# Per-unit softmax normalisation moved from GpSimd to the Vector engine, with the Vector engine's row-maximum schedule rearranged around it

A Trainium2 kernel in raw Bass, reviewed for correctness before it was run.

## The reference

~~~python
import numpy as np
import jax
import jax.numpy as jnp
def _softmax(x, axis=-1):
    return jax.nn.softmax(x, axis=axis)
def _gelu(x):
    return jax.nn.gelu(x, approximate=True)
def _silu(x):
    return jax.nn.silu(x)
def _sigmoid(x):
    return jax.nn.sigmoid(x)
def _layernorm(x, axis=-1, eps=1e-05):
    m = jnp.mean(x, axis=axis, keepdims=True)
    v = jnp.var(x, axis=axis, keepdims=True)
    return (x - m) / jnp.sqrt(v + eps)
def _scatter_add(tgt, idx, src, axis=0):
    return tgt.at[idx].add(src)
def _segment_sum(src, seg, n):
    return jax.ops.segment_sum(src, seg, n)
kernel_name = 'mk_xattn_ffn_d1_seqx_r2_d97cf2'
def setup_inputs(seed: int=0):
    np.random.seed(seed)
    _w = jnp.asarray
    def _rec_inputs():
        import jax
        import jax.numpy as jnp
        _rk = jax.random.key(seed)
        x = -0.0005207 + 1.001 * jax.random.normal(jax.random.fold_in(_rk, 1), (8, 1024, 512), jnp.float32)
        _lenS = 1024 - jax.random.randint(jax.random.fold_in(_rk, 7), (8,), 0, max(1, 1024 // 4) + 1, jnp.int32)
        _lenS2 = 2048 - jax.random.randint(jax.random.fold_in(_rk, 8), (8,), 0, max(1, 2048 // 4) + 1, jnp.int32)
        _ctx_1024P = jax.random.normal(jax.random.fold_in(_rk, 11), (8, 16, 512), jnp.float32)
        _ctx_1024c = jax.random.dirichlet(jax.random.fold_in(_rk, 511), 0.3 * jnp.ones((16,), jnp.float32), (8, 2048))
        _ctx_1024t = jnp.einsum('bsk,bkd->bsd', _ctx_1024c, _ctx_1024P)
        _ctx_1024t = _ctx_1024t * jax.lax.rsqrt(jnp.mean(jnp.square(_ctx_1024t)) + 1e-12) * 0.953939
        ctx_1024 = 2.81802e-05 + 1.00001 * (_ctx_1024t + 0.3 * jax.random.normal(jax.random.fold_in(_rk, 611), (8, 2048, 512), jnp.float32))
        _validS = jnp.arange(1024)[None, :] < _lenS[:, None]
        _validS2 = jnp.arange(2048)[None, :] < _lenS2[:, None]
        _causal = jnp.tril(jnp.ones((1024, 1024), dtype=bool))
        mask_BxS2_bf1 = jnp.ones((8, 2048), dtype=bool)
        return (x, ctx_1024, mask_BxS2_bf1)
    x, ctx_1024, mask_BxS2_bf1 = _rec_inputs()
    def _L0_xattn_setup():
        import jax, jax.numpy as jnp
        import numpy as np
        EMB = 512
        HEADS = 16
        HEAD_DIM = EMB // HEADS
        EPS = 1e-05
        def _layer_norm(x, gamma, beta):
            m = jnp.mean(x, axis=-1, keepdims=True)
            v = jnp.mean(jnp.square(x - m), axis=-1, keepdims=True)
            return (x - m) / jnp.sqrt(v + EPS) * gamma + beta
        key = jax.random.key(seed)
        ks = jax.random.split(key, 8)
        B, Tx, Tc = (2, 512, 4096)
        scale = 1.0 / np.sqrt(EMB)
        return {'x': jax.random.normal(ks[0], (B, Tx, EMB), dtype=jnp.float32), 'context': jax.random.normal(ks[1], (B, Tc, EMB), dtype=jnp.float32), 'context_mask': jnp.ones((B, Tc), dtype=bool), 'Wq': jax.random.normal(ks[2], (EMB, EMB), dtype=jnp.float32) * scale, 'Wk': jax.random.normal(ks[3], (EMB, EMB), dtype=jnp.float32) * scale, 'Wv': jax.random.normal(ks[4], (EMB, EMB), dtype=jnp.float32) * scale, 'Wo': jax.random.normal(ks[5], (EMB, EMB), dtype=jnp.float32) * scale, 'bo': jnp.zeros((EMB,), dtype=jnp.float32), 'g1': jnp.ones((EMB,), dtype=jnp.float32), 'b1': jnp.zeros((EMB,), dtype=jnp.float32), 'g2': jnp.ones((EMB,), dtype=jnp.float32), 'b2': jnp.zeros((EMB,), dtype=jnp.float32)}
    _L0_xattn_all = _L0_xattn_setup()
    _L0_xattn_in = {k: v for k, v in _L0_xattn_all.items() if k in ('Wq', 'Wk', 'Wv', 'Wo', 'bo', 'g1', 'b1', 'g2', 'b2')}
    del _L0_xattn_all
    def _L0_ffn_setup():
        import jax, jax.numpy as jnp
        import numpy as np
        BLOCK_SIZE = 32
        FP6_E2M3_MAX = 7.5
        def _build_fp6_e2m3_grid():
            vals = set()
            for bits in range(64):
                s = bits >> 5 & 1
                e = bits >> 3 & 3
                m = bits & 7
                v = m / 8.0 if e == 0 else (1.0 + m / 8.0) * 2.0 ** (e - 1)
                vals.add(-v if s else v)
            return np.array(sorted(vals), dtype=np.float32)
        _GRID = jnp.asarray(_build_fp6_e2m3_grid())
        def _nearest_on_grid(x, grid):
            idx = jnp.clip(jnp.searchsorted(grid, x), 0, grid.shape[0] - 1)
            idx_lo = jnp.maximum(idx - 1, 0)
            v_hi = grid[idx]
            v_lo = grid[idx_lo]
            return jnp.where(jnp.abs(x - v_lo) <= jnp.abs(x - v_hi), v_lo, v_hi)
        def _mx_quantize(t, eps=1e-30):
            rows, K = t.shape
            blocks = t.reshape(rows, K // BLOCK_SIZE, BLOCK_SIZE)
            scales = jnp.maximum(jnp.max(jnp.abs(blocks), axis=-1) / FP6_E2M3_MAX, eps)
            q = _nearest_on_grid(blocks / scales[..., None], _GRID)
            return (q, scales)
        key = jax.random.key(seed)
        k1, k2, k3 = jax.random.split(key, 3)
        x = jax.random.normal(k1, (8, 4096, 512), dtype=jnp.float32)
        weight = jax.random.normal(k2, (512, 512), dtype=jnp.float32) * 0.02
        bias = jax.random.normal(k3, (512,), dtype=jnp.float32) * 0.02
        return {'x': x, 'weight': weight, 'bias': bias}
    _L0_ffn_all = _L0_ffn_setup()
    _L0_ffn_in = {k: v for k, v in _L0_ffn_all.items() if k in ('weight', 'bias')}
    del _L0_ffn_all
    return {'x': x, 'ctx_1024': ctx_1024, 'mask_BxS2_bf1': mask_BxS2_bf1, 'L0_xattn_Wq': _L0_xattn_in['Wq'], 'L0_xattn_Wk': _L0_xattn_in['Wk'], 'L0_xattn_Wv': _L0_xattn_in['Wv'], 'L0_xattn_Wo': _L0_xattn_in['Wo'], 'L0_xattn_bo': _L0_xattn_in['bo'], 'L0_xattn_g1': _L0_xattn_in['g1'], 'L0_xattn_b1': _L0_xattn_in['b1'], 'L0_xattn_g2': _L0_xattn_in['g2'], 'L0_xattn_b2': _L0_xattn_in['b2'], 'L0_ffn_weight': _L0_ffn_in['weight'], 'L0_ffn_bias': _L0_ffn_in['bias']}
def reference(x, ctx_1024, mask_BxS2_bf1, L0_xattn_Wq, L0_xattn_Wk, L0_xattn_Wv, L0_xattn_Wo, L0_xattn_bo, L0_xattn_g1, L0_xattn_b1, L0_xattn_g2, L0_xattn_b2, L0_ffn_weight, L0_ffn_bias):
    import jax
    import jax.numpy as jnp
    def _L0_xattn_ref(x, context, context_mask, Wq, Wk, Wv, Wo, bo, g1, b1, g2, b2):
        import jax, jax.numpy as jnp
        import numpy as np
        EMB = 512
        HEADS = 16
        HEAD_DIM = EMB // HEADS
        EPS = 1e-05
        def _layer_norm(x, gamma, beta):
            m = jnp.mean(x, axis=-1, keepdims=True)
            v = jnp.mean(jnp.square(x - m), axis=-1, keepdims=True)
            return (x - m) / jnp.sqrt(v + EPS) * gamma + beta
        B, Tx, C = x.shape
        Tc = context.shape[1]
        xn = _layer_norm(x, g1, b1)
        cn = _layer_norm(context, g2, b2)
        q = (xn @ Wq.T).reshape(B, Tx, HEADS, HEAD_DIM)
        k = (cn @ Wk.T).reshape(B, Tc, HEADS, HEAD_DIM)
        v = (cn @ Wv.T).reshape(B, Tc, HEADS, HEAD_DIM)
        scores = jnp.einsum('bqhs,bkhs->bhqk', q, k) / np.sqrt(HEAD_DIM)
        scores = jnp.where(context_mask[:, None, None, :], scores, -jnp.inf)
        attn = jax.nn.softmax(scores, axis=-1)
        out = jnp.einsum('bhqk,bkhs->bqhs', attn, v).reshape(B, Tx, C)
        return out @ Wo.T + bo
    def _L0_ffn_ref(x, weight, bias):
        import jax, jax.numpy as jnp
        import numpy as np
        BLOCK_SIZE = 32
        FP6_E2M3_MAX = 7.5
        def _build_fp6_e2m3_grid():
            vals = set()
            for bits in range(64):
                s = bits >> 5 & 1
                e = bits >> 3 & 3
                m = bits & 7
                v = m / 8.0 if e == 0 else (1.0 + m / 8.0) * 2.0 ** (e - 1)
                vals.add(-v if s else v)
            return np.array(sorted(vals), dtype=np.float32)
        _GRID = jnp.asarray(_build_fp6_e2m3_grid())
        def _nearest_on_grid(x, grid):
            idx = jnp.clip(jnp.searchsorted(grid, x), 0, grid.shape[0] - 1)
            idx_lo = jnp.maximum(idx - 1, 0)
            v_hi = grid[idx]
            v_lo = grid[idx_lo]
            return jnp.where(jnp.abs(x - v_lo) <= jnp.abs(x - v_hi), v_lo, v_hi)
        def _mx_quantize(t, eps=1e-30):
            rows, K = t.shape
            blocks = t.reshape(rows, K // BLOCK_SIZE, BLOCK_SIZE)
            scales = jnp.maximum(jnp.max(jnp.abs(blocks), axis=-1) / FP6_E2M3_MAX, eps)
            q = _nearest_on_grid(blocks / scales[..., None], _GRID)
            return (q, scales)
        batch_shape = x.shape[:-1]
        in_features = x.shape[-1]
        x2 = x.astype(jnp.float32).reshape(-1, in_features)
        w2 = weight.astype(jnp.float32)
        xq, xs = _mx_quantize(x2)
        wq, ws = _mx_quantize(w2)
        xd = (xq * xs[..., None]).reshape(x2.shape)
        wd = (wq * ws[..., None]).reshape(w2.shape)
        out = xd @ wd.T + bias
        return out.reshape(*batch_shape, -1)
    x = x + _L0_xattn_ref(_layernorm(x, axis=-1), ctx_1024, mask_BxS2_bf1, L0_xattn_Wq, L0_xattn_Wk, L0_xattn_Wv, L0_xattn_Wo, L0_xattn_bo, L0_xattn_g1, L0_xattn_b1, L0_xattn_g2, L0_xattn_b2)
    x = x + _L0_ffn_ref(_layernorm(x, axis=-1), L0_ffn_weight, L0_ffn_bias)
    return x
_drawn_inputs = setup_inputs
def setup_inputs(seed=0):
    import zlib
    import numpy as np
    out = dict(_drawn_inputs(seed))
    spreads = {'L0_xattn_bo': (0.0, 0.1),
     'L0_xattn_g1': (1.0, 0.2),
     'L0_xattn_b1': (0.0, 0.452),
     'L0_xattn_g2': (1.0, 0.2),
     'L0_xattn_b2': (0.0, 0.1)}
    factors = {'L0_ffn_bias': 3.546}
    for name, (base, spread) in spreads.items():
        noise = np.random.default_rng([zlib.crc32(name.encode()), seed]).standard_normal(out[name].shape)
        drawn = base * np.exp(spread * noise) if base else spread * noise
        out[name] = jnp.asarray(drawn.astype(out[name].dtype))
    for name, factor in factors.items():
        out[name] = (out[name] * factor).astype(out[name].dtype)
    return out
~~~

## The kernel before

This version passed the check below.

~~~python
from contextlib import ExitStack, contextmanager
import concourse.bass as bass
from concourse import mybir
F32, F16, F8, U8 = mybir.dt.float32, mybir.dt.float16, mybir.dt.float8e4, mybir.dt.uint8
ALU, ACT, AX = mybir.AluOpType, mybir.ActivationFunctionType, mybir.AxisListType
P = 128
HALF = 512
EPS = 1e-5
MASK_K = MASK_Q = 60000.0
MAX_SCALE = 256.0
BLOCK = 32
FP6_MAX, SCALE_MIN = 7.5, 1e-30
FP8_STEP = 64.0
def apart(eng, mark):
    eng.sem_inc(mark, 1)
class Chain:
    def __init__(self, eng, sem, mark):
        self.eng, self.sem, self.mark, self.base, self.n = eng, sem, mark, 0, 0
    def did(self, ins):
        ins.then_inc(self.sem, 1)
        self.n += 1
    def settle(self):
        self.eng.wait_ge(self.sem, self.base + self.n)
    def settle_apart(self):
        self.settle()
        apart(self.eng, self.mark)
    @contextmanager
    def loop(self, count, per):
        with self.eng.Fori(0, count) as i:
            base, n = self.base, self.n
            self.base, self.n = base + n + i * per, 0
            yield i
            assert self.n == per, (self.n, per)
            self.base, self.n = base, n + count * per
def build(nc, x, ctx_in, mask, wqT, wkT, wvT, woT, bo, affine_in, w, wb, out):
    B, T, D = x.shape
    C = ctx_in.shape[1]
    H, HD = 16, D // 16
    CC = D // P
    G = H * HD // P
    J = P // HD
    assert (T, C, D, CC, G, J) == (1024, 2048, 512, 4, 4, 4)
    KT = C // P
    NU = 2 * G
    QT = HALF // P
    XCH, CCH = T // HALF, C // HALF
    NCH = XCH + CCH
    qk = lambda f: [("qk", f, i) for i in range(4)]
    vs = lambda f: [("v", f, i) for i in range(4)]
    FRONT = [p for f in range(NCH) for p in qk(f) + (vs(f) if XCH <= f < NCH - 2 else [])] + vs(NCH - 2) + vs(NCH - 1)
    HEAD = [(r, 0) for r in range(16)] + [(r, 1) for r in range(12, 16)]
    AFTER = {("qk", NCH - 2, i): 2 for i in range(4)} | {("qk", NCH - 1, i): 3 for i in range(4)}
    AFTER |= {p: 3 for p in FRONT[-7:-1]} | {FRONT[-1]: 2}
    NB = D // BLOCK
    SCALE = float(HD) ** -0.5
    TT = T // P
    levels = nc.dram_tensor("levels", [2, HALF], F16, kind="Internal").ap()
    mask_dram = nc.dram_tensor("mask_rows", [B, C], F16, kind="Internal").ap()
    nc.disable_value_cache = True
    with ExitStack() as es:
        sb = lambda name, shape, dt: es.enter_context(nc.sbuf_tensor(name, shape, dt))
        sem = lambda name: es.enter_context(nc.semaphore(name))
        KA = sb("keys_stacked", [P, H * C], F16)
        QA = sb("queries_stacked", [P, NU * J * HALF], F16)
        V = sb("values", [P, KT * D], F32)
        WO, WD = (sb(f"w{n}T", [P, CC, D], F32) for n in "od")
        W3 = sb("wkT_wvT_wqT", [P, 3 * CC * D], F32)
        WK, WV, WQ = (W3[:, CC * D * i:CC * D * i + CC * D].rearrange("p (c d) -> p c d", c=CC) for i in range(3))
        R = sb("region", [P, 8192], F32)
        T4 = [R[:, 2048 * i:2048 * i + 2048].rearrange("p (c t) -> p c t", c=CC) for i in range(2)]
        XB = [t.rearrange("p (n d) -> p n d", n=4) for t in (R[:, 4096:6144], V[:, 12 * D:16 * D])]
        KS = R[:, 6144:8192].bitcast(F16).rearrange("p (s g t) -> p s g t", s=2, g=G)
        PR = [R[:, 2048 * i:2048 * i + 2048] for i in range(4)]
        TS = J * HALF
        AO = QA[:, :].bitcast(F32)
        AO_UNIT = J * HALF // 2
        X1 = R[:, 0:4096].rearrange("p (i d) -> p i d", i=TT)
        XD = [V[:, D * i:D * i + D] for i in range(2)]
        XDT = [V[:, D * (2 + i):D * (3 + i)].rearrange("p (c t) -> p c t", c=CC) for i in range(2)]
        RL = sb("row_sums_inverse", [P, HALF], F32)
        Y8 = RL[:, 0:P].bitcast(F8)
        VR = [sb(f"v_tile{i}", [P, P], F32) for i in range(2)]
        bo_all, wb_all = V[:, 4 * D:5 * D], V[:, 5 * D:6 * D]
        ident = sb("ident", [P, P], F32)
        ones = sb("ones", [P, HD], F32)
        zeros = sb("zeros", [HD, P], F16)
        affine = sb("affine", [P, 4, CC], F32)
        stats = sb("stats", [P, 4, 6], F32)
        mv = sb("mean_var", [P, 4, 2], F32)
        ve = sb("var_eps", [P, 4], F32)
        rs = sb("rstd", [P, 4], F32)
        mhalf = sb("minus_half", [P, 4], F32)
        minus1 = sb("minus_one", [P, 1], F32)
        mpart = sb("max_parts", [P, 2, J * QT, 2], F32)
        nmax = sb("minus_max", [P, 2, J * QT], F32)
        mT = [sb(f"max_rows{i}", [J * QT, P], F16) for i in range(2)]
        amax, qscale, inv64, scale64 = (sb(n, [P, NB], F32) for n in ("amax", "qscale", "inv64", "scale64"))
        PS = es.enter_context(nc.psum_tensor("banks", [P, 8, HALF], F32))
        MXB = [PS[:, 0:2, :], PS[:, 2:4, :]]
        STB = [PS[:, 4, :], PS[:, 5, :]]
        OB, LB = PS[:, 6, :], PS[:, 7, :]
        PJB = [OB, LB]
        TURN = PS[0:J * QT, 4, 0:P]
        bank = lambda c: PS[:, c, :]
        s_w = sem("weights_loaded")
        s_wr = sem("projection_weights_loaded")
        s_id = sem("ident_steps")
        s_cst = sem("constants_set")
        s_msk = sem("mask_steps")
        s_mdr = sem("mask_rows_stored")
        s_mk = sem("mask_row_loaded")
        s_x = [sem(f"tokens_loaded{i}") for i in range(2)]
        s_ve = sem("variance_ready")
        s_rs = sem("rstd_ready")
        s_nx = sem("tokens_normalised")
        s_tp = sem("transposed")
        s_te = sem("transposed_copied")
        s_pj = sem("projected")
        s_k1 = sem("high_part_written")
        s_k2 = sem("low_part_written")
        s_vv = sem("values_written")
        s_kd = sem("stacked_rows_stored")
        s_mxf = sem("max_scores_made")
        s_mxd = sem("max_scores_reduced")
        s_nm = sem("maxima_ready")
        s_mt = sem("maxima_transposed")
        s_mc = sem("maxima_copied")
        s_mr = sem("maxima_row_stored")
        s_st = sem("scores_made")
        s_ex = sem("exponentials_made")
        s_pv = sem("pv_steps_done")
        s_pr = sem("exponentials_paired")
        s_cb = sem("pairs_added")
        s_on = sem("unit_outputs_copied")
        s_inv = sem("row_sums_inverted")
        s_an = sem("unit_normalised")
        s_xl = sem("residual_loaded")
        s_xb = sem("residual_biased")
        s_op = sem("out_projected")
        s_x1 = sem("x1_made")
        s_nz = sem("x1_normalised")
        s_fb = sem("x1_biased")
        s_xd = sem("quantised")
        s_tt = sem("quantised_transposed")
        s_tc = sem("quantised_copied")
        s_ff = sem("ffn_done")
        s_y = sem("y_made")
        s_out = sem("out_stored")
        s_dve = sem("vector_chain")
        s_aparts = [sem(f"mark{i}") for i in range(3)]
        blk = es.enter_context(nc.Block())
        @blk.sync
        def _(e):
            e.dma_start(R[0:B, 0:C // 4].bitcast(U8), mask).then_inc(s_w, 16)
            e.dma_start(WO[:, :, :], woT.rearrange("(c p) n -> p c n", p=P)).then_inc(s_w, 16)
            e.dma_start(affine[:, :, :], affine_in).then_inc(s_w, 16)
            e.dma_start(XB[0], w.rearrange("(n p) c -> p n c", p=P)).then_inc(s_w, 16)
            e.wait_ge(s_msk, 2)
            e.dma_start(mask_dram, R[0:B, 1024:1024 + C // 2].bitcast(F16)).then_inc(s_mdr, 16)
            e.wait_ge(s_cst, 2)
            e.dma_start(levels.rearrange("(a r) c -> a r c", a=1),
                        QA[0:1, 0:2 * HALF].rearrange("a (r c) -> a r c", r=2)).then_inc(s_mdr, 16)
            e.wait_ge(s_mdr, 32)
            e.dma_start(KA[3 * HD + 1:3 * HD + 2, :].rearrange("p (o t) -> p o t", t=HALF),
                        levels[0:1].rearrange("a (o t) -> a o t", o=1)
                        .broadcast_to([1, H * C // HALF, HALF])).then_inc(s_mk, 16)
            def projection_weights():
                for dst, src in ((WQ, wqT), (WK, wkT), (WV, wvT)):
                    e.dma_start(dst, src.rearrange("(c p) n -> p c n", p=P)).then_inc(s_wr, 16)
            projection_weights()
            e.wait_ge(s_tt, 4)
            with e.Fori(0, B) as b:
                xb = x[bass.ds(b, 1)].rearrange("a (c n p) d -> p (a c) n d", p=P, n=4)
                cb = ctx_in[bass.ds(b, 1)].rearrange("a (c n p) d -> p (a c) n d", p=P, n=4)
                def load(c):
                    e.dma_start(XB[c % 2], xb[:, c] if c < XCH else cb[:, c - XCH]).then_inc(s_x[c % 2], 16)
                def stack(c):
                    e.wait_ge(s_k2, (b * NCH + c + 1) * G)
                    parts = (0, 0, 1) if c >= XCH else (0, 1, 0)
                    for i, part in enumerate(parts):
                        for j in range(J):
                            rows = slice(HD * i, HD * i + HD)
                            k0 = (c - XCH) * HALF
                            dst = KAv[rows, :, j, k0:k0 + HALF] if c >= XCH else QAv[rows, :, c, j, :]
                            e.dma_start(dst, KS[HD * j:HD * j + HD, part, :, :]).then_inc(s_kd, 16)
                KAv = KA[:, :].rearrange("p (g j t) -> p g j t", g=G, j=J)
                QAv = QA[:, :].rearrange("p (g q j t) -> p g q j t", g=G, q=2, j=J)
                load(0)
                e.dma_start(KA[3 * HD:3 * HD + 1, :].rearrange("p (h t) -> p h t", h=H),
                            mask_dram[bass.ds(b, 1), :].rearrange("b (o t) -> b o t", o=1)
                            .broadcast_to([1, H, C])).then_inc(s_mk, 16)
                e.dma_start(QA[3 * HD:3 * HD + 1, :].rearrange("p (o t) -> p o t", t=HALF),
                            levels[1:2].rearrange("a (o t) -> a o t", o=1)
                            .broadcast_to([1, NU * J, HALF])).then_inc(s_mk, 16)
                load(1)
                for c in range(NCH):
                    if c + 2 < NCH:
                        e.wait_ge(s_tp, b * (CC * NCH) + CC * (c + 1))
                        load(c + 2)
                    stack(c)
                with e.Fori(0, NU // 2) as g:
                    for q in range(2):
                        e.wait_ge(s_mc, b * NU + 2 * g + q + 1)
                        e.dma_start(QA[3 * HD + 1:3 * HD + 2, bass.ds((2 * g + q) * J * HALF, J * HALF)]
                                    .rearrange("o (r p) -> o r p", p=P), mT[q][:, :]).then_inc(s_mr, 16)
                e.wait_ge(s_pv, b * (NU * KT) + NU * KT + 4)
                for row, src in ((bo_all, bo), (wb_all, wb)):
                    e.dma_start(row, src.rearrange("(a n) -> a n", a=1).broadcast_to([P, D])).then_inc(s_xl, 16)
                for h in range(2):
                    e.dma_start(X1[:, 4 * h:4 * h + 4, :], xb[:, h]).then_inc(s_xl, 16)
                projection_weights()
                ob = out[bass.ds(b, 1)].rearrange("a (i p) d -> p (a i) d", p=P)
                for i in range(TT):
                    e.wait_ge(s_y, b * TT + i + 1)
                    e.dma_start(ob[:, i, :], X1[:, i, :]).then_inc(s_out, 16)
                e.wait_ge(s_out, b * (16 * TT) + 16 * TT)
                apart(e, s_aparts[1])
            e.wait_ge(s_wr, (B + 1) * 48)
        @blk.gpsimd
        def _(e):
            e.memset(ident[:, :], 0.0).then_inc(s_id, 1)
            e.wait_ge(s_id, 1)
            e.affine_select(out=ident[:, :], in_=ident[:, :], compare_op=ALU.not_equal, fill=1.0, base=0,
                            pattern=[[-1, P]], channel_multiplier=1).then_inc(s_id, 1)
            e.memset(ones[:, :], 1.0).then_inc(s_pv, 4)
            e.memset(zeros[:, :], 0.0).then_inc(s_ex, 2)
            e.memset(minus1[:, :], -1.0)
            for i, (s, n) in enumerate(((s_on, 1), (s_an, 1), (s_pr, 2), (s_cb, 1))):
                e.memset(VR[i // 2][:, 64 * (i % 2):64 * (i % 2) + 64], 0.0).then_inc(s, n)
            e.memset(mhalf[:, :], -0.5).then_inc(s_mxd, 2)
            e.wait_ge(s_mxd, 2)
            e.memset(QA[0:1, 0:HALF], MAX_SCALE).then_inc(s_cst, 1)
            e.memset(QA[0:1, HALF:2 * HALF], MASK_Q).then_inc(s_cst, 1)
            e.wait_ge(s_cst, 2)
            e.wait_ge(s_w, 16 * 4)
            e.tensor_copy(R[0:B, 2048:2048 + C], R[0:B, 0:C // 4].bitcast(U8)).then_inc(s_msk, 1)
            e.wait_ge(s_msk, 1)
            e.tensor_scalar(R[0:B, 1024:1024 + C // 2].bitcast(F16), R[0:B, 2048:2048 + C], MASK_K, -MASK_K,
                            ALU.mult, ALU.add).then_inc(s_msk, 1)
            def rstd(count, n=4):
                e.wait_ge(s_ve, count)
                e.tensor_tensor(rs[:, 0:n], ve[:, 0:n], mhalf[:, 0:n], ALU.pow).then_inc(s_rs, 1)
            per = CCH + 2 * XCH + TT
            with e.Fori(0, B) as b:
                with e.Fori(0, CCH + 2 * XCH) as c:
                    rstd(b * per + c + 1)
                with e.Fori(0, G) as g:
                    for q in range(2):
                        n = e.snap(b * NU + 2 * g + q)
                        for k in range(KT // 4):
                            first = W3[:, (k % 2) * TS:(k % 2) * TS + TS]
                            e.wait_ge(s_ex, n * (KT * J) + (4 * k + 1) * J + J + 2)
                            e.wait_ge(s_pv, n * KT + 4 * k + 4)
                            e.tensor_tensor(first, PR[0], PR[1], ALU.add).then_inc(s_pr, 1)
                            if k < KT // 4 - 1:
                                e.wait_ge(s_ex, n * (KT * J) + (4 * k + 3) * J + J + 2)
                                e.wait_ge(s_cb, n * 3 + k + 1)
                                e.tensor_tensor(W3[:, 2 * TS:3 * TS], PR[2], PR[3], ALU.add).then_inc(s_pr, 1)
                        e.wait_ge(s_on, n + 2)
                        e.tensor_tensor(RL[:, :], RL[:, :], minus1[:, :].broadcast_to([P, HALF]),
                                        ALU.pow).then_inc(s_inv, 1)
                        e.wait_ge(s_inv, n + 1)
                        ao = AO[:, bass.ds((2 * g + q) * AO_UNIT, HALF)]
                        e.tensor_tensor(ao, ao, RL[:, :], ALU.mult).then_inc(s_an, 1)
                e.wait_ge(s_xl, b * 64 + 64)
                for i in range(TT + 1):
                    if i < TT:
                        e.tensor_tensor(X1[:, i, :], X1[:, i, :], bo_all, ALU.add).then_inc(s_xb, 1)
                        rstd(b * per + CCH + 2 * XCH + i + 1, 1)
                    if i > 0:
                        e.wait_ge(s_nz, b * TT + i)
                        e.tensor_tensor(X1[:, i - 1, :], X1[:, i - 1, :], wb_all, ALU.add).then_inc(s_fb, 1)
        @blk.vector
        def _(e):
            ch = Chain(e, s_dve, s_aparts[2])
            def norm_stats(tiles, n, count):
                for i, t in enumerate(tiles):
                    ch.did(e.bn_stats(stats[:, i, :], t))
                ch.settle_apart()
                for i in range(n):
                    ch.did(e.bn_aggr(mv[:, i, :], stats[:, i, :]))
                ch.settle()
                e.tensor_scalar(ve[:, 0:n], mv[:, 0:n, 1], EPS, None, ALU.add).then_inc(s_ve, 1)
                e.wait_ge(s_rs, count)
            def centre(dst, src, i):
                return e.tensor_scalar(dst, src, mv[:, i, 0:1], rs[:, i:i + 1], ALU.subtract, ALU.mult)
            def fp6(t):
                tb = t.rearrange("p (k e) -> p k e", e=BLOCK)
                yb = Y8.rearrange("p (k e) -> p k e", e=BLOCK)
                ch.did(e.tensor_reduce(amax[:, :], tb, AX.X, ALU.max, apply_absolute_value=True))
                ch.settle()
                ch.did(e.tensor_scalar(qscale[:, :], amax[:, :], 1.0 / FP6_MAX, SCALE_MIN, ALU.mult, ALU.max))
                ch.settle()
                ch.did(e.reciprocal(inv64[:, :], qscale[:, :]))
                ch.did(e.tensor_scalar(scale64[:, :], qscale[:, :], FP8_STEP, None, ALU.mult))
                ch.settle()
                ch.did(e.tensor_scalar(inv64[:, :], inv64[:, :], 1.0 / FP8_STEP, None, ALU.mult))
                ch.settle_apart()
                ch.did(e.tensor_tensor(yb, tb, inv64[:, :].rearrange("p (k o) -> p k o", o=1)
                                       .broadcast_to([P, NB, BLOCK]), ALU.mult, saturate=False))
                ch.settle_apart()
                return e.tensor_tensor(tb, yb, scale64[:, :].rearrange("p (k o) -> p k o", o=1)
                                       .broadcast_to([P, NB, BLOCK]), ALU.mult)
            e.wait_ge(s_w, 16 * 4)
            for n in range(4):
                fp6(XB[0][:, n, :]).then_inc(s_xd, 1)
            per_norm, per_tile = 8, 8
            per_batch = CCH * per_norm + XCH * (2 * per_norm + 4) + TT * per_tile
            calls = CCH + 2 * XCH + TT
            with ch.loop(B, per_batch) as b:
                def norm(c, twice):
                    tiles = [XB[c % 2][:, i, :] for i in range(4)]
                    e.wait_ge(s_x[c % 2], b * (8 * NCH) + c // 2 * 16 + 16)
                    k = 2 * min(c, XCH) + max(c - XCH, 0)
                    norm_stats(tiles, 4, b * calls + k + 1)
                    if twice:
                        for i in range(4):
                            ch.did(centre(tiles[i], tiles[i], i))
                        ch.settle()
                        norm_stats(tiles, 4, b * calls + k + 2)
                    for i in range(4):
                        last = centre(tiles[i], tiles[i], i)
                    last.then_inc(s_nx, 1)
                def low_part(f, i):
                    j = FRONT.index(("qk", f, i))
                    e.wait_ge(s_k1, b * (NCH * G) + G * f + i + 1)
                    e.tensor_tensor(KS[:, 1, i, :], PJB[j % 2], KS[:, 0, i, :], ALU.subtract).then_inc(s_k2, 1)
                NH = 2 * J * QT * NU
                def reduce_half(idx, parity, buf, r, h):
                    e.wait_ge(s_mxf, b * NH + idx + 1)
                    e.tensor_reduce(mpart[:, buf, bass.ds(r, 1), h], MXB[parity], AX.XY, ALU.max).then_inc(s_mxd, 1)
                def max_row(idx, buf, r):
                    for h in range(2):
                        reduce_half(idx + h, h, buf, r, h)
                def maxima(buf, n, reduced):
                    e.wait_ge(s_mxd, b * NH + reduced + 2)
                    e.tensor_reduce(nmax[:, buf, :], mpart[:, buf, :, :], AX.X, ALU.max, negate=True).then_inc(s_nm, 1)
                def add_pairs(m, n, k, at):
                    e.wait_ge(s_pr, m * 7 + 2 * k + 4)
                    first = W3[:, bass.ds(at, TS)]
                    e.tensor_tensor(first, first, W3[:, 2 * TS:3 * TS], ALU.add).then_inc(s_cb, 1)
                def unit(g, q, last):
                    n = 2 * g + q
                    idx = 40 + 32 * n
                    m = e.snap(b * NU + n)
                    end = last and q == 1
                    def quad(k, head, prev, at, buf):
                        for t in range(QT):
                            if head is not None:
                                max_row(idx + 8 * k + 2 * t, buf, head * QT + t)
                            if t == 1 and prev is not None:
                                add_pairs(m, n, prev, at)
                    quad(0, None if end else 0, None, None, 1 - q)
                    with e.Fori(1, KT // 4 - 1) as k:
                        quad(k, None if end else k, k - 1, (k - 1) * TS, 1 - q)
                    if not end:
                        maxima(1 - q, n + 1, idx + 24)
                    quad(KT // 4 - 1, None if last else J - 1, KT // 4 - 2, 0, q)
                norm(0, True)
                done = 0
                for p, f, i in FRONT:
                    if p == "qk":
                        if i == 0 and f + 1 < NCH:
                            norm(f + 1, f + 1 < XCH)
                        low_part(f, i)
                    for _ in range(AFTER.get((p, f, i), 0)):
                        r, u = HEAD[done % 20]
                        reduce_half(done, done % 2, u, r, done // 20)
                        done += 1
                        if done == 36:
                            maxima(0, 0, 36)
                with e.Fori(0, G - 1) as g:
                    unit(g, 0, False)
                    unit(g, 1, False)
                unit(G - 1, 0, True)
                unit(G - 1, 1, True)
                def x1_tile(i):
                    e.wait_ge(s_op, b * TT + i + 1)
                    e.wait_ge(s_xb, b * TT + i + 1)
                    e.tensor_tensor(X1[:, i, :], bank(i % 2), X1[:, i, :], ALU.add).then_inc(s_x1, 1)
                    e.wait_ge(s_x1, b * TT + i + 1)
                    norm_stats([X1[:, i, :]], 1, b * calls + CCH + 2 * XCH + i + 1)
                    if i >= 2:
                        e.wait_ge(s_tt, 4 + b * TT + i - 1)
                    centre(XD[i % 2], X1[:, i, :], 0).then_inc(s_nz, 1)
                    e.wait_ge(s_nz, b * TT + i + 1)
                    fp6(XD[i % 2]).then_inc(s_xd, 1)
                def y_tile(i):
                    e.wait_ge(s_ff, b * TT + i + 1)
                    e.wait_ge(s_fb, b * TT + i + 1)
                    e.tensor_tensor(X1[:, i, :], bank(4 + i % 2), X1[:, i, :], ALU.add).then_inc(s_y, 1)
                x1_tile(0)
                for i in range(1, TT):
                    x1_tile(i)
                    y_tile(i - 1)
                y_tile(TT - 1)
        @blk.scalar
        def _(e):
            for n in range(4):
                e.wait_ge(s_tt, n + 1)
                e.activation(WD[:, :, n * P:n * P + P], PS[:, n % 2, :].rearrange("p (c t) -> p c t", c=CC),
                             ACT.Copy).then_inc(s_tc, 1)
            with e.Fori(0, B) as b:
                def turned(c, buf, x_side):
                    for cc in range(CC):
                        e.wait_ge(s_tp, b * (CC * NCH) + CC * c + cc + 1)
                        e.activation(T4[buf][:, cc, :], bank(4 + cc % 2), ACT.Identity,
                                     bias=affine[:, 2 * x_side + 1, cc:cc + 1],
                                     scale=affine[:, 2 * x_side, cc:cc + 1]).then_inc(s_te, 1)
                def high_part(f, i, j):
                    if f > 0 and i == 0:
                        e.wait_ge(s_kd, (b * NCH + f) * (16 * 3 * J))
                    e.wait_ge(s_pj, b * len(FRONT) + j + 1)
                    e.activation(KS[:, 0, i, :], PJB[j % 2], ACT.Copy).then_inc(s_k1, 1)
                def value(f, i, j):
                    e.wait_ge(s_pj, b * len(FRONT) + j + 1)
                    e.activation(V[:, bass.ds((4 * (f - XCH) + i) * D, D)], PJB[j % 2], ACT.Copy).then_inc(s_vv, 1)
                def exps(m, g, k, u):
                    kt = 4 * k + u
                    e.wait_ge(s_pv, m * KT + kt + 1)
                    if u % 2 == 0:
                        e.wait_ge(s_pr, m * 7 + (2 * k + u // 2 + 1 if u or k else 2))
                    for j in range(J):
                        e.wait_ge(s_st, (m * KT + kt) * J + j + 1)
                        e.activation(PR[u % 4][:, j * HALF:j * HALF + HALF], STB[j % 2], ACT.Exp,
                                     scale=SCALE).then_inc(s_ex, 1)
                        if j == 1:
                            e.wait_ge(s_pv, m * KT + kt + 3)
                            e.activation(VR[u % 2][:, :], V[:, bass.ds(kt * D + g * P, P)], ACT.Copy)
                def turned_maxima(n, buf):
                    e.wait_ge(s_mt, b * NU + n + 1)
                    e.activation(mT[buf][:, :], TURN, ACT.Copy, scale=1.0 / MAX_SCALE).then_inc(s_mc, 1)
                def unit(g, q, last):
                    n = 2 * g + q
                    m = e.snap(b * NU + n)
                    end = last and q == 1
                    ng = g + q
                    with e.Fori(0, KT // 4 - 1) as k:
                        for u in range(4):
                            exps(m, g, k, u + 1)
                    exps(m, g, KT // 4 - 1, 1)
                    exps(m, g, KT // 4 - 1, 2)
                    if not end:
                        e.wait_ge(s_mr, 16 * (m + 1))
                        turned_maxima(n + 1, 1 - q)
                    exps(m, g, KT // 4 - 1, 3)
                    if not end:
                        exps(m + 1, ng, 0, 0)
                    e.wait_ge(s_pv, m * KT + KT + 4)
                    e.wait_ge(s_an, m + 1)
                    e.activation(AO[:, bass.ds(n * AO_UNIT, HALF)], OB, ACT.Copy)
                    e.activation(RL[:, :], LB, ACT.Copy).then_inc(s_on, 1)
                turned(0, 0, 1)
                for j, (p, f, i) in enumerate(FRONT):
                    if p == "qk":
                        high_part(f, i, j)
                        if i == G - 1 and f + 1 < NCH:
                            turned(f + 1, (f + 1) % 2, int(f + 1 < XCH))
                    else:
                        value(f, i, j)
                turned_maxima(0, 0)
                exps(b * NU, 0, 0, 0)
                with e.Fori(0, G - 1) as g:
                    unit(g, 0, False)
                    unit(g, 1, False)
                unit(G - 1, 0, True)
                unit(G - 1, 1, True)
                for i in range(TT):
                    e.wait_ge(s_tt, 4 + b * TT + i + 1)
                    if i >= 2:
                        e.wait_ge(s_ff, b * TT + i - 1)
                    e.activation(XDT[i % 2], bank(2 + i % 2).rearrange("p (c t) -> p c t", c=CC),
                                 ACT.Copy).then_inc(s_tc, 1)
        @blk.tensor
        def _(e):
            def turn(dst, src):
                for i in range(4):
                    mm = e.transpose(dst[:, i * P:i * P + P], src(i), ident[:, :])
                return mm
            e.wait_ge(s_id, 2)
            for n in range(4):
                e.wait_ge(s_xd, n + 1)
                if n >= 2:
                    e.wait_ge(s_tc, n - 1)
                turn(bank(n % 2), lambda c: XB[0][:, n, c * P:c * P + P]).then_inc(s_tt, 1)
            e.wait_ge(s_tc, 4)
            e.wait_ge(s_w, 16 * 4)
            with e.Fori(0, B) as b:
                def turn_chunk(c):
                    e.wait_ge(s_nx, b * NCH + c + 1)
                    for cc in range(CC):
                        k = CC * c + cc
                        if k >= 2:
                            e.wait_ge(s_te, b * (CC * NCH) + k - 1)
                        turn(bank(4 + cc % 2), lambda i: XB[c % 2][:, i, cc * P:cc * P + P]).then_inc(s_tp, 1)
                def contract(bank, lhs, rhs):
                    for cc in range(CC):
                        mm = e.matmul(bank, lhs(cc), rhs(cc), start=(cc == 0), stop=(cc == CC - 1))
                    return mm
                def front():
                    turn_chunk(0)
                    e.wait_ge(s_wr, b * 48 + 48)
                    done = 0
                    for j, (p, f, i) in enumerate(FRONT):
                        if p == "qk" and i == 0:
                            e.wait_ge(s_te, b * (CC * NCH) + CC * (f + 1))
                        if j >= 2:
                            p2, f2, i2 = FRONT[j - 2]
                            if p2 == "qk":
                                e.wait_ge(s_k2, b * (NCH * G) + G * f2 + i2 + 1)
                            else:
                                e.wait_ge(s_vv, b * KT + 4 * (f2 - XCH) + i2 + 1)
                        tok = T4[f % 2]
                        if p == "qk":
                            W = WK if f >= XCH else WQ
                            contract(PJB[j % 2], lambda cc: W[:, cc, i * P:i * P + P],
                                     lambda cc: tok[:, cc, :]).then_inc(s_pj, 1)
                        else:
                            contract(PJB[j % 2], lambda cc: tok[:, cc, i * P:i * P + P],
                                     lambda cc: WV[:, cc, :]).then_inc(s_pj, 1)
                        if p == "qk" and i == G - 1 and f + 1 < NCH:
                            turn_chunk(f + 1)
                        for _ in range(AFTER.get((p, f, i), 0)):
                            if done == 0:
                                e.wait_ge(s_kd, (b * NCH + XCH + CCH // 2) * (16 * 3 * J))
                                e.wait_ge(s_mk, b * 32 + 48)
                            if done == 20:
                                e.wait_ge(s_kd, (b * NCH + NCH) * (16 * 3 * J))
                            r, u = HEAD[done % 20]
                            max_half(b * NH + done, done % 2, (u * J + r // QT) * HALF + r % QT * P, r // QT * C,
                                     done // 20)
                            done += 1
                NH = 2 * J * QT * NU
                MXR, STR = 3 * HD + 1, 3 * HD + 2
                def max_half(count, parity, qa, ka, h):
                    e.wait_ge(s_mxd, count + 1)
                    for k in range(2):
                        mm = e.matmul(MXB[parity][:, k, :], QA[0:MXR, bass.ds(qa, P)],
                                      KA[0:MXR, bass.ds(ka + (2 * h + k) * HALF, HALF)], start=True, stop=True)
                    mm.then_inc(s_mxf, 1)
                def turn_maxima(m, buf):
                    e.wait_ge(s_nm, m + 1)
                    e.matmul(TURN, nmax[:, buf, :], ident[:, :], start=True, stop=True).then_inc(s_mt, 1)
                def scores(ex, ka, qa, u, row=None):
                    for j in range(J):
                        if row and j >= 2:
                            max_half(row[0] + j - 2, j - 2, *row[1:], j - 2)
                        e.wait_ge(s_ex, ex + u * J + j + 1)
                        e.matmul(STB[j % 2], KA[0:STR, bass.ds(ka + j * C + u * P, P)],
                                 QA[0:STR, bass.ds(qa + j * HALF, HALF)], start=True, stop=True).then_inc(s_st, 1)
                def weigh(ex, u, end, sums=(), between=None):
                    e.wait_ge(s_ex, ex + u * J + J + 2)
                    for j in range(J):
                        mm = e.matmul(OB[HD * j:HD * j + HD, :], VR[u % 2][:, HD * j:HD * j + HD],
                                      PR[u][:, j * HALF:j * HALF + HALF], start=False, stop=end, skip_group_check=True)
                    if between:
                        between()
                    for i, (src, at, wait) in enumerate(sums):
                        if wait:
                            e.wait_ge(*wait)
                        for j in range(J):
                            mm = e.matmul(LB[HD * j:HD * j + HD, :], ones[:, :], src[:, at + j * HALF:at + (j + 1) * HALF],
                                          start=False, stop=end and i == len(sums) - 1, skip_group_check=True)
                    mm.then_inc(s_pv, 1)
                def clear(m):
                    e.wait_ge(s_on, m + 1)
                    for bank in (OB, LB):
                        e.matmul(bank[:, 0:2], zeros[:, :], zeros[:, 0:2], start=True, stop=False,
                                 skip_group_check=True)
                def unit(g, q, last):
                    m = e.snap(b * NU + 2 * g + q)
                    end = last and q == 1
                    ng, nq = (g, 1) if q == 0 else (g + 1, 0)
                    K3 = KT // 4 - 1
                    clear(m)
                    for k in range(K3 + 1):
                        ex = e.snap(m * (KT * J) + k * 4 * J)
                        ka = e.snap(g * (J * C) + 4 * k * P)
                        qa = e.snap((2 * g + q) * (J * HALF))
                        cb = e.snap(m * 3 + k)
                        rows = [None] * QT
                        if not (last if k == K3 else end):
                            count = e.snap(b * NH + 2 * g * (2 * J * QT) + (40 + 2 * J * QT * q + 8 * k))
                            to, tq = (g + 1, q) if k == K3 else (ng, nq)
                            mq = e.snap((2 * to + tq) * (J * HALF) + k * HALF)
                            mk = e.snap(to * (J * C) + k * C)
                            rows = [(count + 2 * t, mq + t * P, mk) for t in range(QT)]
                        if k < K3:
                            for u in range(4):
                                scores(ex, ka, qa, u + 1, rows[u])
                                added = [(W3, (k - 1) * TS, (s_cb, cb + 1))] if u == 3 and k > 0 else []
                                weigh(ex, u, False, added)
                            continue
                        def turn_next():
                            e.wait_ge(s_ex, ex + 2 * J + 5)
                            turn_maxima(m + 1, 1 - q)
                        scores(ex, ka, qa, 1, rows[0])
                        weigh(ex, 0, False)
                        scores(ex, ka, qa, 2, rows[1])
                        weigh(ex, 1, False, (), None if end else turn_next)
                        if not end:
                            e.wait_ge(s_mc, m + 2)
                        scores(ex, ka, qa, 3, rows[2])
                        weigh(ex, 2, False, [(PR[2], 0, None), (W3, 0, (s_cb, cb + 1))])
                        if not end:
                            e.wait_ge(s_mr, 16 * (m + 2))
                            scores(ex, e.snap(ng * (J * C) - 4 * P), e.snap((2 * ng + nq) * (J * HALF)), 4, None)
                        weigh(ex, 3, True, [(PR[3], 0, None), (W3, TS, (s_pr, m * 7 + 9))])
                        if rows[3]:
                            for h in range(2):
                                max_half(rows[3][0] + h, h, *rows[3][1:], h)
                front()
                turn_maxima(b * NU, 0)
                e.wait_ge(s_mr, 16 * (b * NU) + 16)
                scores(b * (NU * KT * J), 0, 0, 0)
                with e.Fori(0, G - 1) as g:
                    unit(g, 0, False)
                    unit(g, 1, False)
                unit(G - 1, 0, True)
                unit(G - 1, 1, True)
                e.wait_ge(s_an, b * NU + NU + 1)
                for i in range(TT + 1):
                    if i < TT:
                        if i >= 2:
                            e.wait_ge(s_x1, b * TT + i - 1)
                        contract(bank(i % 2), lambda cc: AO[:, bass.ds((2 * cc + i // 4) * AO_UNIT + i % 4 * P, P)],
                                 lambda cc: WO[:, cc, :]).then_inc(s_op, 1)
                    if i > 0:
                        k = i - 1
                        e.wait_ge(s_xd, 4 + b * TT + k + 1)
                        if k >= 2:
                            e.wait_ge(s_tc, 4 + b * TT + k - 1)
                        turn(bank(2 + k % 2), lambda c: XD[k % 2][:, c * P:c * P + P]).then_inc(s_tt, 1)
                        e.wait_ge(s_tc, 4 + b * TT + k + 1)
                        if k >= 2:
                            e.wait_ge(s_y, b * TT + k - 1)
                        contract(bank(4 + k % 2), lambda cc: XDT[k % 2][:, cc, :],
                                 lambda cc: WD[:, cc, :]).then_inc(s_ff, 1)
def kernel(x, ctx_1024, mask_BxS2_bf1, L0_xattn_Wq, L0_xattn_Wk, L0_xattn_Wv, L0_xattn_Wo, L0_xattn_bo,
           L0_xattn_g1, L0_xattn_b1, L0_xattn_g2, L0_xattn_b2, L0_ffn_weight, L0_ffn_bias):
    import numpy as np
    import concourse.bacc as bacc
    from concourse.bass_utils import run_bass_kernel_spmd
    lay = np.ascontiguousarray
    ins = {
        "x": lay(x), "context": lay(ctx_1024), "mask": lay(mask_BxS2_bf1).view(np.uint8),
        "wqT": lay(np.transpose(L0_xattn_Wq)), "wkT": lay(np.transpose(L0_xattn_Wk)),
        "wvT": lay(np.transpose(L0_xattn_Wv)), "woT": lay(np.transpose(L0_xattn_Wo)), "bo": lay(L0_xattn_bo),
        "affine": lay(np.stack([np.asarray(a).reshape(-1, P).T for a in
                                (L0_xattn_g2, L0_xattn_b2, L0_xattn_g1, L0_xattn_b1)], axis=1)),
        "w": lay(L0_ffn_weight), "wb": lay(L0_ffn_bias),
    }
    nc = bacc.Bacc("TRN2", target_bir_lowering=False, num_devices=1)
    aps = [nc.dram_tensor(f"in_{k}", a.shape, mybir.dt.from_np(a.dtype), kind="ExternalInput").ap()
           for k, a in ins.items()]
    y = nc.dram_tensor("out", ins["x"].shape, F32, kind="ExternalOutput").ap()
    build(nc, *aps, y)
    r = run_bass_kernel_spmd(nc, [{f"in_{k}": a for k, a in ins.items()}], core_ids=[0])
    return r.results[0]["out"]
~~~

## The change

The change takes the per-unit inversion of the softmax row sums and the scaling of the attention output off GpSimd, which then only adds pairs of exponentials, and gives both to the Vector engine. The inversion becomes four quarter-width `reciprocal` calls in place of one `pow` with -1, so the `minus1` constant goes away. The Vector engine interleaves the quarters with the first four row-maximum reductions belonging to the following unit. Those reductions therefore move from the head of a unit to the tail of the one before, with a short prologue ahead of the first unit.

~~~diff
--- before.py
+++ after.py
@@ -89,9 +89,8 @@
         mv = sb("mean_var", [P, 4, 2], F32)
         ve = sb("var_eps", [P, 4], F32)
         rs = sb("rstd", [P, 4], F32)
         mhalf = sb("minus_half", [P, 4], F32)
-        minus1 = sb("minus_one", [P, 1], F32)
         mpart = sb("max_parts", [P, 2, J * QT, 2], F32)
         nmax = sb("minus_max", [P, 2, J * QT], F32)
         mT = [sb(f"max_rows{i}", [J * QT, P], F16) for i in range(2)]
         amax, qscale, inv64, scale64 = (sb(n, [P, NB], F32) for n in ("amax", "qscale", "inv64", "scale64"))
@@ -223,9 +222,8 @@
             e.affine_select(out=ident[:, :], in_=ident[:, :], compare_op=ALU.not_equal, fill=1.0, base=0,
                             pattern=[[-1, P]], channel_multiplier=1).then_inc(s_id, 1)
             e.memset(ones[:, :], 1.0).then_inc(s_pv, 4)
             e.memset(zeros[:, :], 0.0).then_inc(s_ex, 2)
-            e.memset(minus1[:, :], -1.0)
             for i, (s, n) in enumerate(((s_on, 1), (s_an, 1), (s_pr, 2), (s_cb, 1))):
                 e.memset(VR[i // 2][:, 64 * (i % 2):64 * (i % 2) + 64], 0.0).then_inc(s, n)
             e.memset(mhalf[:, :], -0.5).then_inc(s_mxd, 2)
             e.wait_ge(s_mxd, 2)
@@ -255,14 +253,8 @@
                             if k < KT // 4 - 1:
                                 e.wait_ge(s_ex, n * (KT * J) + (4 * k + 3) * J + J + 2)
                                 e.wait_ge(s_cb, n * 3 + k + 1)
                                 e.tensor_tensor(W3[:, 2 * TS:3 * TS], PR[2], PR[3], ALU.add).then_inc(s_pr, 1)
-                        e.wait_ge(s_on, n + 2)
-                        e.tensor_tensor(RL[:, :], RL[:, :], minus1[:, :].broadcast_to([P, HALF]),
-                                        ALU.pow).then_inc(s_inv, 1)
-                        e.wait_ge(s_inv, n + 1)
-                        ao = AO[:, bass.ds((2 * g + q) * AO_UNIT, HALF)]
-                        e.tensor_tensor(ao, ao, RL[:, :], ALU.mult).then_inc(s_an, 1)
                 e.wait_ge(s_xl, b * 64 + 64)
                 for i in range(TT + 1):
                     if i < TT:
                         e.tensor_tensor(X1[:, i, :], X1[:, i, :], bo_all, ALU.add).then_inc(s_xb, 1)
@@ -347,16 +339,26 @@
                     def quad(k, head, prev, at, buf):
                         for t in range(QT):
                             if head is not None:
                                 max_row(idx + 8 * k + 2 * t, buf, head * QT + t)
-                            if t == 1 and prev is not None:
+                            if t == 1:
                                 add_pairs(m, n, prev, at)
-                    quad(0, None if end else 0, None, None, 1 - q)
                     with e.Fori(1, KT // 4 - 1) as k:
                         quad(k, None if end else k, k - 1, (k - 1) * TS, 1 - q)
                     if not end:
                         maxima(1 - q, n + 1, idx + 24)
                     quad(KT // 4 - 1, None if last else J - 1, KT // 4 - 2, 0, q)
+                    for t in range(QT):
+                        if not last:
+                            max_row(idx + 32 + 2 * t, q, t)
+                        if t == 0:
+                            e.wait_ge(s_on, m + 2)
+                        part = RL[:, t * P:t * P + P]
+                        inv = e.reciprocal(part, part)
+                    inv.then_inc(s_inv, 1)
+                    e.wait_ge(s_inv, m + 1)
+                    ao = AO[:, bass.ds(n * AO_UNIT, HALF)]
+                    e.tensor_tensor(ao, ao, RL[:, :], ALU.mult).then_inc(s_an, 1)
                 norm(0, True)
                 done = 0
                 for p, f, i in FRONT:
                     if p == "qk":
@@ -368,8 +370,10 @@
                         reduce_half(done, done % 2, u, r, done // 20)
                         done += 1
                         if done == 36:
                             maxima(0, 0, 36)
+                for t in range(QT):
+                    max_row(40 + 2 * t, 1, t)
                 with e.Fori(0, G - 1) as g:
                     unit(g, 0, False)
                     unit(g, 1, False)
                 unit(G - 1, 0, True)
~~~

## The check

The check is the build for the chip, then a run in the instruction-level simulator with its race detector on. The run must end, and the outputs must be finite and agree with the reference within bounds. The ways it can end:

A. it passes
B. a data race: two accesses to the same memory (SBUF, PSUM or DRAM) that nothing orders, a PSUM bank conflict among them
C. a semaphore race: a wait that different increments can meet, or an increment or clear that is not ordered with a wait and can change what the wait sees
D. deadlock or hang: instructions wait on each other for ever, whether the build finds the cycle, the simulator stops, or the run times out
E. NaN or inf turns up in an output or on the way
F. wrong values: finite, but they differ from the reference by more than the check allows
G. a read of memory that was never written or still holds another tile's data, or an access out of bounds
H. the build refuses the kernel: no space, an operand or instruction that the hardware rules do not allow, or a check of the builder such as low-precision accumulation
I. the chip stops the program with an error

## The review, before the run

**Order of the row-maximum reductions.** This is the riskiest part. PE numbers its halves from `40 + 32*n + 8*k`.
- The old `quad(0)` of unit n used indices idx..idx+7, buffer `1 - q`, rows 0..3.
- The prologue `max_row(40 + 2 * t, 1, t)` covers unit 0.
- The tail of unit n uses `idx + 32 + 2 * t`, which is unit n+1's idx. Its buffer `q` equals `1 - q` of unit n+1.
- At g=2, q=1 (n=5) the tail covers 232..239, and PE's unit 6 at k=0 starts at 192+40=232.
- `if not last` skips the tail in units 6 and 7. Unit 7 has no successor rows, and unit 6's successor is the `end` unit, whose rows are `None`.
- The total is 40 + 6·32 + 24 = 256 = NH.
- `maxima(1 - q, n + 1, idx + 24)` still follows exactly idx+24 reductions: 8 from the earlier tail and 16 from quads 1 and 2.

**`mpart` reuse.** The tail of unit n writes buffer q, last read by unit n-1's `maxima`, whose `s_nm` PE waits for before it makes the halves that the tail waits for on `s_mxf`. Unit n's own `maxima` reads buffer 1-q. Safe.

**Deadlock.**
- The tail's first `max_row` needs PE inside unit n+1, after `clear`, which waits for `s_on`. ACT raises `s_on` after `s_pv` and `s_an >= m+1`. The latter needs only unit n-1's normalisation, already issued by Vector.
- Vector's own `wait_ge(s_on, m + 2)` asks for that same event. In units 6 and 7 no row comes first, and ACT's copy needs nothing later from Vector.
- PE at k=0 needs no `s_cb`. Its first need is at k=1, u=3, after the rows that Vector's first `add_pairs` follows.
- ACT needs unit n's `s_an` only at the end of unit n+1. No cycle found.

**RL and AO.**
- ACT writes both after `s_an >= m+1` and raises `s_on` on the second copy. Vector waits for `m + 2`; the initial memset gives 1.
- The last reciprocal raises `s_inv`, and Vector waits for `m + 1` before multiplying, which the same-engine read-after-write needs. The Trainium skill ("VectorE: DVE Perf Modes") says the drain alone does not make that safe.
- One increment for four writes follows the code's own pattern: `last.then_inc(s_nx, 1)` covers four `centre` calls.
- AO slot n covers the queries of unit n only. Their last reader, the unit's scores, precedes `s_pv`. PE then reads slots n+1 and n+2.
- `Y8` aliases RL, but the `fp6` in `x1_tile` runs after `s_op`, which follows PE's wait on all eight `s_an` steps.

**GpSimd without its `s_on` wait.** This deserves the least trust, since GpSimd can now enter the next unit earlier.
- At k=0 it waits for `s_pv >= 16n+4`. The seed is 4, so all weighings of earlier units, with their reads of W3, are complete.
- `W3[:, 2 * TS:3 * TS]` is guarded by `s_cb >= 3n+1`, meaning all three additions of each earlier unit.
- At k=1, `W3[:, TS:]` was last read by the previous unit's weighing 15, also covered.
- The PR buffers stay guarded by `s_pr`, still 7 per unit.
- The X1 and weight reloads wait for the final `s_pv`, which implies the last `s_pr` and `s_cb`.

**Semaphore races.** `s_an` now has two incrementers, GpSimd's seed and Vector. ACT waits for the seed (`s_an >= 1`) before unit 0's `s_on`, and Vector increments after that `s_on`, so the two are ordered. ACT's next `s_on` waits for Vector's `s_an`, so each wait meets one increment. `s_inv` is Vector-only.

**Add loop.** `prev` is now never None: k-1 in {0, 1}, then 2, giving three `s_cb` steps per unit as before. `Chain` counts are untouched, so its `per` assertion holds.

**Operands and banks.** The multiply's SBUF inputs both start at partition 0. Its dynamic slice, wait and increment have the form of `add_pairs`. The largest dynamic offset is 5·1024+512, within 8192. `minus1` has no remaining use. PE reuses banks 0 and 1 for the out-projection only after `s_an`, which now also follows Vector's last MXB read.

**Numerics.** LB is written on all 128 partitions and holds positive sums. `reciprocal` replaces `pow` with -1 at fp32.

A 90%, B 3%, C 2%, D 3%, E 0.3%, F 0.9%, G 0.3%, H 0.4%, I 0.1%

Forecast: A

## The result

The version passed the check.

## An earlier try

An earlier version of this change deadlocked:

~~~text
DeadlockException: Deadlock detected!
simulate(): machine quiescent with 7 timeline(s) still parked — deadlock:
  core 0 I-19908: parked on SemWait { wait: SyncWait { sync_type: semaphore, id: 123, ant_name: Some("maxima_copied"), wait_mode: sem_ge_reg, wait_value: None, wait_reg: Some("SP_tmp_260") }, receive_overhead_ns: 0 }
  core 0 I-19947: parked on SemWait { wait: SyncWait { sync_type: semaphore, id: 131, ant_name: Some("row_sums_inverted"), wait_mode: sem_ge_reg, wait_value: None, wait_reg: Some("Pool_tmp_641") }, receive_overhead_ns: 8 }
  core 0 I-20530: parked on SemWait { wait: SyncWait { sync_type: semaphore, id: 128, ant_name: Some("exponentials_paired"), wait_mode: sem_ge_reg, wait_value: None, wait_reg: Some("Activation_tmp_5957") }, receive_overhead_ns: 4 }
  core 0 I-21330: parked on SemWait { wait: SyncWait { sync_type: semaphore, id: 126, ant_name: Some("exponentials_made"), wait_mode: sem_ge_reg, wait_value: None, wait_reg: Some("PE_tmp_14145") }, receive_overhead_ns: 12 }
[cut]
~~~

From that version to this one:

~~~diff
--- before.py
+++ after.py
@@ -254,9 +254,6 @@
                                 e.wait_ge(s_ex, n * (KT * J) + (4 * k + 3) * J + J + 2)
                                 e.wait_ge(s_cb, n * 3 + k + 1)
                                 e.tensor_tensor(W3[:, 2 * TS:3 * TS], PR[2], PR[3], ALU.add).then_inc(s_pr, 1)
-                        e.wait_ge(s_inv, n + 1)
-                        ao = AO[:, bass.ds((2 * g + q) * AO_UNIT, HALF)]
-                        e.tensor_tensor(ao, ao, RL[:, :], ALU.mult).then_inc(s_an, 1)
                 e.wait_ge(s_xl, b * 64 + 64)
                 for i in range(TT + 1):
                     if i < TT:
@@ -358,6 +355,9 @@
                         part = RL[:, t * P:t * P + P]
                         inv = e.reciprocal(part, part)
                     inv.then_inc(s_inv, 1)
+                    e.wait_ge(s_inv, m + 1)
+                    ao = AO[:, bass.ds(n * AO_UNIT, HALF)]
+                    e.tensor_tensor(ao, ao, RL[:, :], ALU.mult).then_inc(s_an, 1)
                 norm(0, True)
                 done = 0
                 for p, f, i in FRONT:
~~~

## Which parts matter

Each of these was run through the same check:

- the change without its part at lines 359 to 359 (from `norm(0, True)`) of the kernel before: deadlocked ("DeadlockException: Deadlock detected! / simulate(): machine quiescent with 6 timeline(s) still parked — deadlock: /   core 0 I-19566: parked on SemWait { wait: SyncWait { sync_type: semaphore, id: 123, ant_name: Some("maxima_copied"), wait_mode: sem_ge_reg, wait_value: None, wait_reg: Some("SP_tmp_260") }, receive_overhead_ns: 0 }")

## Why

The riskiest place is the Vector engine's tail of each unit. It mixes work for the next unit (`max_row(idx + 32 + 2 * t, q, t)`) with work that finishes this one (`e.reciprocal(part, part)`). The earlier try shows what that mix costs if another engine waits for its result.

**The cycle of the earlier try, in code order.** Take unit n and m = n + 1.
- Vector: `max_row` for t = 3 comes before the fourth reciprocal, which carries `inv.then_inc(s_inv, 1)`.
- GpSimd: `e.wait_ge(s_inv, n + 1)` stood at the end of unit n, before the first pair addition of unit m.
- ACT: `exps(m, g, 0, 4)` waits for `s_pr >= m*7 + 3`. With the seed of 2 and 7 additions per unit, that is the first pair addition of unit m. The wait comes before that call's first `s_ex` step.
- PE: `scores(ex, ka, qa, 4, rows[3])` waits at j = 2 for `s_ex >= ex + 19`. With the seed of 2 that is the 17th exponential of unit m, the first one of `exps(m, g, 0, 4)`. The second half of row 3 is made only at j = 3, after that wait.

Vector's tail therefore waits for PE, PE for ACT, ACT for GpSimd, and GpSimd for Vector. The printed report agrees: Pool is parked on `row_sums_inverted`, Activation on `exponentials_paired` and PE on `exponentials_made`. The report is cut, so Vector's own wait on `s_mxf` is deduced from the code. SP's wait on `maxima_copied` lies downstream and holds up no link of this cycle.

**Why this version holds.** The wait and the multiply moved to Vector, after the last reciprocal. GpSimd now goes straight to the next unit. Its first addition there needs `s_ex >= 64m + 10`, eight exponentials, and `s_pv >= 16m + 4`, met once the previous units are weighed. Neither depends on Vector's tail of unit n, so `s_pr` reaches 7m + 3 and the chain advances. ACT needs unit n's `s_an` only before its output copies at the end of unit n + 1.

**Reduction order.** PE's order did not change, so Vector must still consume halves in the same sequence. The prologue takes 40 to 47. Each tail takes idx + 32 to idx + 39, the first eight indices of the following unit. `if not last` stops after n = 5, and the total is 40 + 6·32 + 24 = 256 = `NH`. A tail started at another index would pair a reduction with the wrong half or wait for one not yet made (not run).

**The run without the inserted tail.** It deadlocked, which shows that the tail carries needed work. Among what vanishes with it are the indices 72 to 79 for unit 1 and every Vector increment of `s_an`. By the counts, either would stop the program. PE's half 74 needs `s_mxd >= 75`, while 72 reductions and the seed give 74. ACT in unit 1 needs `s_an >= 2`, while the seed gives 1. The single printed line does not tell which stall came first, but by the code it is PE's: ACT reaches its `s_an` wait in unit 1 only once all of that unit is weighed.

**`RL` and `AO`.** ACT copies both and then raises `s_on`. Vector waits for `m + 2` before the first reciprocal, and `e.wait_ge(s_inv, m + 1)` separates the reciprocals from the multiply. ACT overwrites `RL` only after `s_an`. Without the `s_inv` wait the multiply would read `RL` with nothing but program order behind the reciprocals (not run).

**Not settled.** No run isolates the prologue, the `if not last` guard, the quarter-width split or the removal of GpSimd's `s_on` wait. No timing is shown, so nothing says whether the move makes the kernel faster.

## On a chip

The pass leaves open how often the Vector multiply and `add_pairs`, each with two SBUF inputs, block GpSimd's pair additions on the shared port; the Trainium skill ("SBUF — State Buffer") describes that as an exclusive lock, so it would cost time rather than correctness. It also leaves open whether `s_inv`, attached only to the fourth reciprocal, covers the first three writes on the chip; no run on a chip is shown.

## The review in hindsight

The forecast was right. The steps that carried it were the index count (tail idx + 32 to idx + 39, total 256 = NH) and the remark that "ACT needs unit n's `s_an` only at the end of unit n+1", which shows that the new Vector-side multiply does not feed back into the next unit's start.

There is a real gap in the deadlock section. It follows "The tail's first `max_row`" into PE's unit n+1 but does not follow the last one. The second half of row 3 sits behind `s_ex >= ex + 19`, which needs `exps(m, g, 0, 4)` and therefore GpSimd's first `s_pr` of that unit. GpSimd is absent from that section, although this is the path that deadlocked the earlier try. "No cycle found" thus rested on an incomplete trace.

The missing link holds here because GpSimd no longer waits for `s_inv` at the end of a unit. The review's GpSimd section came close: it named that engine's earlier entry into the next unit as the place of least trust, but it examined it only for overwritten buffers. Asking what Vector's tail in turn needs from GpSimd could have shown that this entry must not wait for the tail.

## What to carry to other kernels

When an engine's end-of-unit work is interleaved with work that needs the next unit to advance, trace the last interleaved item through every engine, not only the first. Any engine that waits for the end-of-unit result before starting its own share of the next unit can close a cycle, as GpSimd did in the earlier try. When a step moves between engines, check what the old engine's in-order queue held up behind it, as well as the buffers it guarded.
